# A change to a kernel

A Trainium2 kernel in raw Bass. Each change is traced through the code before it is run; then its result is given, and at the end why.

## The inputs

From the reference program:

~~~python
kernel_name = 'mk_lm_tower_d2_tok_ids768_r4_9cca65'
~~~

The reference program's inputs, by name, type and shape:

~~~text
x: int32 [4, 1024]
L0_tok_embed_matrix: float32 [50257, 192]
L0_attn_W_in: float32 [192, 384]
L0_attn_conv_w: float32 [192, 1, 3]
L0_attn_conv_b: float32 [192]
L0_attn_B: float32 [192, 8]
L0_attn_C: float32 [192, 8]
L0_attn_D: float32 [192]
L0_attn_W_out: float32 [192, 192]
L0_ffn_g1: float32 [192]
L0_ffn_b1: float32 [192]
L0_ffn_g2: float32 [192]
L0_ffn_b2: float32 [192]
L0_ffn_Wr: float32 [192]
L0_ffn_br: float32 []
L0_ffn_Wq: float32 [192, 192]
L0_ffn_bq: float32 [192]
L0_ffn_Wk: float32 [192, 192]
L0_ffn_bk: float32 [192]
L0_ffn_Wv: float32 [192, 192]
L0_ffn_bv: float32 [192]
L0_ffn_Wo: float32 [192, 192]
L0_ffn_bo: float32 [192]
L0_ffn_Wm: float32 [192, 192]
L0_ffn_bm: float32 [192]
L0_ffn_W1: float32 [192, 768]
L0_ffn_bf1: float32 [768]
L0_ffn_W2: float32 [768, 192]
L0_ffn_bf2: float32 [192]
L1_attn_w_attn: float32 [192, 576]
L1_attn_b_attn: float32 [576]
L1_attn_w_proj: float32 [192, 192]
L1_attn_b_proj: float32 [192]
L1_attn_w_mem: float32 [192, 384]
L1_attn_b_mem: float32 [384]
L1_attn_w_alpha: float32 [384, 192]
L1_attn_b_alpha: float32 [192]
L1_attn_memory_features: float32 [1, 100, 192]
L1_ffn_w1: float32 [768, 192]
L1_ffn_g1: float32 [192]
L1_ffn_w2: float32 [192, 768]
L1_ffn_g2: float32 [768]
~~~

## The kernel

This version passes the check below. Parts that the changes do not touch are left out, as marked.

~~~python
from contextlib import ExitStack
import concourse.bass as bass
from concourse import mybir
F32 = mybir.dt.float32
BF16 = mybir.dt.bfloat16
I32 = mybir.dt.int32
ALU = mybir.AluOpType
ACT = mybir.ActivationFunctionType
AX = mybir.AxisListType
P = 128
D = 192
CH = 96
# ... lines 13 to 15 left out
T = L // P
HT = T // 2
HALF = 512
# ... lines 19 to 30 left out
MAGIC = 12582912.0
# ... lines 32 to 68 left out
def build(nc, A, out):
    ctx = ExitStack()
    with ctx:
        def sb(name, shape, dt=F32):
            return ctx.enter_context(nc.sbuf_tensor(name, shape, dt))
# ... lines 74 to 104 left out
        g1bc = sb("g1bc", [P, D])
# ... lines 106 to 129 left out
        R1 = acc_out[0:CH, :, :]
        junkg = acc_out[:, :, :].rearrange("p a n -> p (a n)")[:, 0:F]
        acc_mem = sb("acc_mem", [P, HALF])
        junk2 = sb("junk2", [P, P])
        vsum = junk2[:, 0:4 * VC].rearrange("p (t d) -> p t d", t=4)
        nmp = sb("nmp", [P, T, 2])
        nm = sb("nm", [P, T, 2])
# ... lines 137 to 142 stand in the diff
        for x in range(2):
            o = Slot()
            slots.append(o)
            o.x = x
            nx = str(x)
            o.s = {n: sem("s_" + n + nx) for n in OWN}
            o.X = sb("X" + nx, [P, T, D])
            o.U = sb("U" + nx, [P, T, D])
            o.HS = sb("HS" + nx, [P, T, D])
# ... lines 152 to 167 left out
            o.HG = R[:, 0:HT * F].rearrange("p (t f) -> p t f", t=HT)
            o.PSEL = Er[:, x * W0:(x + 1) * W0].rearrange("p (t n) -> p t n", t=T)
            low, mid = Er[:, x * 1792:x * 1792 + 768], Er[:, x * 1792 + 768:x * 1792 + 1792]
            o.XQ = low.bitcast(BF16).rearrange("p (t d) -> p t d", t=T)
            o.XQT = mid[0:CH, :].bitcast(BF16).rearrange("p (c n) -> p c n", c=2)
            o.e2 = mid[:, 0:768].rearrange("p (i t d) -> p i t d", i=2, t=2)
# ... lines 174 to 182 left out
            flat = o.X[0:QP, 0:3, :].rearrange("p t d -> p (t d)")
            o.sum0 = flat[:, 0:24 * VC].rearrange("p (n d) -> p n d", d=VC)
            o.rec0 = o.X[0:QP, 3, 0:24]
            o.st = sb("st" + nx, [P, T, 6])
            o.mv = sb("mv" + nx, [P, T, 2])
            o.rn = sb("rn" + nx, [P, T])
            o.rnn = sb("rnn" + nx, [P, T])
# ... lines 190 to 197 left out
            o.amax = sb("amax" + nx, [P, T])
            o.qsc = sb("qsc" + nx, [P, T])
# ... lines 200 to 207 left out
            o.D2 = [o.O, o.S]
# ... lines 209 to 214 left out
        memt = Er[0:CH + 1, 0:2 * MS].rearrange("p (c n) -> p c n", c=2)
        memn = Er[0:MS, 256:256 + D]
        w1q = Er[:, 512:512 + 768].bitcast(BF16).rearrange("p (t d) -> p t d", t=T)
        w2q = Er[:, 1280:1280 + 768].bitcast(BF16).rearrange("p (t f) -> p t f", t=2)
        splm = Er[0:CH, 2048:2048 + 3 * MSP].bitcast(BF16).rearrange("p (a c n) -> p a c n", a=3, c=2)
        wmem = slots[0].XT
        w1 = slots[0].X[:, 0:FC, :]
# ... lines 222 to 228 stand in the diff
        ovw = out.rearrange("(q x) (a t p) d -> x a q p t d", x=2, a=2, p=P)
        def cm(w, p=CH):
            return w.rearrange("(c p) n -> p c n", p=p)
        def heads_of(scr, c):
            return scr[c * CH:(c + 1) * CH, :, :].rearrange("d j n -> (d j) n").rearrange("(h q) n -> q h n", q=KP)
        def at(p, o, count, n):
            return p * (2 * count) + (o.x * count + n)
# ... lines 236 to 257 left out
        def _(sp):
# ... lines 259 to 279 left out
            load(g1bc[:], A["L1_ffn_g1"].partition_broadcast(P))
# ... lines 281 to 287 left out
            def spread_parts(dst, src, same, done):
                for part, (j0, j1) in enumerate(SAME_Q):
                    parts = src[:, part:part + 1, :].to_broadcast([src.shape[0], j1 - j0, src.shape[2]]) if same else src[:, 0:j1 - j0, :]
# ... lines 291 to 310 left out
            def heads1(p, o, heads):
                for h in heads:
# ... lines 313 to 317 left out
                    else:
                        sp.wait_ge(s["stile"], p * NSTEP + STEPS * (m - KRING) + 9)
# ... lines 320 to 322 left out
            for p in range(NPAIR):
# ... lines 324 to 345 left out
                for half in range(2):
                    for o in slots:
                        sp.wait_ge(o.s["outs"], p * 4 + 2 * half + 2)
                        sp.dma_start(ovw[o.x, half][p], o.HS[:, HT * half:HT * half + HT, :]).then_inc(o.s["stored"], 16)
# ... lines 350 to 354 left out
        def _(g):
            k = [0]
            def link(ins):
                k[0] += 1
                ins.then_inc(s["plink"], 1)
                g.wait_ge(s["plink"], k[0])
# ... lines 361 to 386 left out
            def rsqrt(o, dst, src, eps, h=slice(0, T)):
                link(g.tensor_scalar(o.tp[:, h], src, eps, None, ALU.add))
                return g.tensor_tensor(dst, o.tp[:, h], neghalf[:, h], ALU.pow)
            def inverse_deviation(p, o, n, second=None):
                g.wait_ge(o.s["stats"], p * 5 + n + 1)
                ins = rsqrt(o, o.rn[:], o.mv[:, :, 1], LN_EPS)
# ... lines 393 to 396 left out
                link(g.tensor_tensor(o.tp[:], o.mv[:, :, 1], o.rn[:], ALU.mult))
                link(g.tensor_tensor(o.rnn[:], o.tp[:], o.rn[:], ALU.mult))
                link(rsqrt(o, o.rnn[:], o.rnn[:], second))
                g.tensor_tensor(o.rnn[:], o.rnn[:], o.rn[:], ALU.mult).then_inc(o.s["rstd"], 1)
            def gather(p, o):
                for t in range(T):
                    b = 2 * p + o.x
                    g.indirect_dma_start(o.U[:, t, :], None, A["L0_tok_embed_matrix"][:],
# ... lines 405 to 408 left out
            for p in range(NPAIR):
                if p:
                    g.wait_ge(s["stile"], p * NSTEP)
# ... lines 412 to 422 left out
                for half in range(2):
                    for o in slots:
                        h = slice(HT * half, HT * half + HT)
                        g.wait_ge(o.s["hss"], p * 8 + HT * half + HT)
                        link(g.tensor_scalar(o.tp[:, h], o.ss[:, h], 1.0 / F, None, ALU.mult))
                        rsqrt(o, o.rn[:, h], o.tp[:, h], RMS_EPS, h).then_inc(o.s["hrms"], 1)
        @block.tensor
        def _(pe):
# ... lines 431 to 460 left out
            def turn(p, o, job, src, ready):
                for i in range(4):
# ... lines 463 to 465 left out
                    pe.wait_ge(o.s["evac"], p * 28 + 4 * job + i + 1)
                    for t in range(4):
                        ins = nc.tensor.transpose(o.D2[i % 2][0:CH, t * P:(t + 1) * P], src[:, 4 * half + t, c * CH:(c + 1) * CH], ident[:])
                    ins.then_inc(o.s["turned"], 1)
            def turn_norm(p, o, job):
                turn(p, o, job, o.X, [(o.s["xnorm"], p * 8 + 2 * job + 1), (o.s["xnorm"], p * 8 + 2 * job + 2)])
            def evacuated(p, o, job):
                pe.wait_ge(o.s["evac"], p * 28 + 4 * job + 4 + 2)
# ... lines 474 to 487 left out
            def values(p, o, use, w, off):
                banks = (o.R2, o.D2)[use]
# ... lines 490 to 511 left out
            def outproj(p, o):
                pe.wait_ge(o.s["gated"], p * 2 + 2)
                for i in range(4):
                    if i >= 2:
                        pe.wait_ge(s["h1"], at(p, o, 4, i - 1))
                    for t in (2 * i, 2 * i + 1):
                        for c in range(2):
                            ins = nc.tensor.matmul(o.D2[i % 2][:, (t % 2) * D:(t % 2 + 1) * D], o.CUM[:, c, t * P:(t + 1) * P], wout[:, c, :],
# ... lines 520 to 529 left out
            def scores_row(p, o):
                pe.wait_ge(s["score"], at(p, o, 1, 1))
                pe.wait_ge(o.s["resid"], p * 14 + 4)
                for t in range(T):
                    ins = nc.tensor.transpose(o.ST[:, t * P:(t + 1) * P], o.sc[:, t:t + 1].to_broadcast([P, P]), ident[:])
                ins.then_inc(s["srow_turned"], 1)
                for j in range(3):
                    for t in range(T):
                        lhs = o.X[:, t, j * CH:(j + 1) * CH] if j < 2 else ones[:, 0:CH]
                        ins = nc.tensor.matmul(o.O[0:CH, 16 + j:17 + j], lhs, o.sc[:, t:t + 1], start=t == 0, stop=t == T - 1)
                ins.then_inc(s["pooled"], 1)
            def pick(p, o):
                pe.wait_ge(s["picks"], at(p, o, 2, 2))
                for c in range(2):
                    for t in range(T):
                        ins = nc.tensor.matmul(o.S[0:CH, c * 2 * QP:(c + 1) * 2 * QP], o.X[:, t, c * CH:(c + 1) * CH], o.PSEL[:, t, :],
# ... lines 546 to 551 left out
            def premix(p, o):
                pe.wait_ge(s["mixin"], at(p, o, 2, 2))
                for i in range(4):
                    if i >= 2:
                        pe.wait_ge(s["precopied"], at(p, o, 4, i - 1))
                    for t in (2 * i, 2 * i + 1):
                        for c in range(2):
                            r = CH + c
                            ins = nc.tensor.matmul(o.D2[i % 2][:, (t % 2) * D:(t % 2 + 1) * D], o.XT[0:r, c, t * P:(t + 1) * P], wm[0:r, c, :], start=c == 0, stop=c == 1)
                    ins.then_inc(s["premixed"], 1)
            def turn_rank(p, o):
                pe.wait_ge(o.s["resid"], p * 14 + 6)
                for t in range(T):
                    ins = nc.tensor.transpose(o.ST[:, t * P:(t + 1) * P], o.rank[:, t:t + 1].to_broadcast([P, P]), ident[:])
# ... lines 566 to 679 left out
            def mix(p, o):
                pe.wait_ge(s["pt"], at(p, o, 1, 1))
                pe.wait_ge(s["atts"], at(p, o, 1, 1))
                for i in range(4):
                    if i >= 2:
                        pe.wait_ge(s["merged"], at(p, o, 4, i - 1))
                    for t in (2 * i, 2 * i + 1):
                        for q in range(2):
                            ins = nc.tensor.matmul(o.D2[i % 2][:, (t % 2) * D:(t % 2 + 1) * D], o.PT[0:QC, q, t * P:(t + 1) * P], o.ATS[0:QC, q, :], start=q == 0, stop=q == 1)
                    ins.then_inc(s["mixed"], 1)
# ... lines 690 to 700 left out
            def back(p, o, half):
                pe.wait_ge(o.s["gelu"], p * 12 + FC * (half + 1))
                for i in (2 * half, 2 * half + 1):
                    if i >= 2:
                        pe.wait_ge(o.s["h2"], p * 4 + i - 1)
                    for t in (2 * i, 2 * i + 1):
                        d = o.D2[i % 2][:, (t % 2) * D:(t % 2 + 1) * D]
                        for f in range(FC):
                            nc.tensor.matmul(d, o.hid[:, f, t % HT * P:(t % HT + 1) * P], wf2[:, f, :], start=f == 0, stop=False)
# ... lines 710 to 753 left out
            def attention(p):
# ... lines 755 to 767 left out
                def scores(h, j):
                    i = h * STEPS + j
                    k = h % KRING
                    pe.wait_ge(s["exps"], p * NSTEP + i + 1)
# ... lines 772 to 782 left out
                    ins.then_inc(s["stile"], 1)
                def weigh(h, run):
                    half, first = run // 2, STEPS * h + 2 * run
                    pe.wait_ge(s["exps"], p * NSTEP + first + 4)
# ... lines 787 to 792 left out
                    ins.then_inc(s["pv"], 2)
                def weigh_memory(h):
                    i = STEPS * h + 8
                    pe.wait_ge(s["exps"], p * NSTEP + i + 3)
# ... lines 797 to 800 left out
                    ins.then_inc(s["pv"], 1)
# ... lines 802 to 844 left out
            def alphas(p, o):
                evacuated(p, o, 5)
                for i in range(4):
                    if i >= 2:
                        pe.wait_ge(s["alphae"], at(p, o, 4, i - 1))
                    for t in (2 * i, 2 * i + 1):
                        d = o.D2[i % 2][:, (t % 2) * D:(t % 2 + 1) * D]
# ... lines 852 to 855 left out
                    ins.then_inc(s["alpha"], 1)
            def fused(p, o):
                evacuated(p, o, 6)
                for i in range(4):
                    if i >= 2:
                        pe.wait_ge(s["h3"], at(p, o, 4, i - 1))
                    for t in (2 * i, 2 * i + 1):
                        for c in range(2):
                            r = CH + c
                            ins = nc.tensor.matmul(o.D2[i % 2][:, (t % 2) * D:(t % 2 + 1) * D], o.XT[0:r, c, t * P:(t + 1) * P], wpr[0:r, c, :], start=c == 0, stop=c == 1)
                    ins.then_inc(s["fproj"], 1)
# ... lines 867 to 873 stand in the diff
                    for t in range(4):
                        ins = nc.tensor.transpose(sb16[0:CH, t * P:(t + 1) * P], o.XQ[:, 4 * half + t, c * CH:(c + 1) * CH], identb[:])
                    ins.then_inc(s["qturned"], 1)
            def bit_up(p, o, t):
                if t == 0:
                    pe.wait_ge(s["qcopied"], at(p, o, 4, 4))
                else:
                    pe.wait_ge(o.s["bgelu"], p * 8 + t)
                for n0, n1 in ((0, HALF), (HALF, F)):
                    for c in range(2):
                        ins = nc.tensor.matmul(o.ST[:, n0:n1], o.XQT[:, c, t * P:(t + 1) * P], wb1[:, c, n0:n1], start=c == 0, stop=c == 1)
                ins.then_inc(o.s["bhid"], 1)
# ... lines 886 to 900 left out
            for p in range(NPAIR):
# ... lines 902 to 951 left out
                for o in slots:
                    whole = (s["reduced"], p * NUNITS + NUNITS + 2)
                    turn(p, o, 4, o.U, [whole, whole])
                    turn(p, o, 5, o.X, [whole, whole])
                for o in slots:
                    alphas(p, o)
                for o in slots:
                    turn(p, o, 6, o.U, [(s["fusedx"], at(p, o, 4, 2)), (s["fusedx"], at(p, o, 4, 4))])
                for o in slots:
# ... lines 961 to 967 stand in the diff
                    for o in slots:
                        turn_hidden(p, o, t)
                    if t < HT:
                        for o in slots:
                            bit_up(p, o, t + HT)
                    for o in slots:
                        bit_down(p, o, t)
        @block.scalar
        def _(act):
            A_ = nc.scalar.activation
# ... lines 978 to 980 left out
            A_(memt[0:CH, :, :], S[0][0:CH, 0:2 * P].rearrange("p (c n) -> p c n", c=2)[:, :, 0:MS], ACT.Copy).then_inc(s["pa"], 1)
            act.wait_ge(s["pp"], 3)
            A_(splm[:, 0, :, 0:MS], S[1][0:CH, 0:2 * P].rearrange("p (c n) -> p c n", c=2)[:, :, 0:MS], ACT.Copy).then_inc(a.s["hi"], 1)
            act.wait_ge(s["pp"], 4)
            A_(vm[:, :, 0:DH], ST[0][0:MS, 0:D].rearrange("p (h d) -> p h d", h=H), ACT.Copy).then_inc(s["pa"], 1)
            act.wait_ge(s["pd"], 1)
            A_(splm[:, 1, :, 0:MS], R1[:, 0, 0:2 * MSP].rearrange("p (c n) -> p c n", c=2)[:, :, 0:MS], ACT.Copy).then_inc(s["pa"], 1)
            act.wait_ge(s["pp"], 6)
            A_(wb1[:, 0, :], ST[1][0:CH, 0:HALF].bitcast(BF16)[:, 0:F], ACT.Copy)
            A_(wb1[:, 1, :], ST[1][0:CH, HALF:2 * HALF].bitcast(BF16)[:, 0:F], ACT.Copy)
            A_(wb2[:, 0:3, :], ST[0][:, 0:HALF].bitcast(BF16)[:, 0:3 * D].rearrange("p (f d) -> p f d", f=3), ACT.Copy).then_inc(a.s["evac"], 2)
            A_(wb2[:, 3:6, :], ST[0][:, HALF:2 * HALF].bitcast(BF16)[:, 0:3 * D].rearrange("p (f d) -> p f d", f=3), ACT.Copy).then_inc(z.s["evac"], 2)
            def evac(p, o, job, dst, scale=None, bias=None):
                for i in range(4):
                    half, c = i // 2, i % 2
                    act.wait_ge(o.s["turned"], p * 28 + 4 * job + i + 1)
                    d = dst[0:CH, c, half * HALF:(half + 1) * HALF]
                    if scale is None:
                        ins = A_(d, o.D2[i % 2][0:CH, :], ACT.Copy)
                    else:
                        ins = A_(d, o.D2[i % 2][0:CH, :], ACT.Identity, scale=cols[:, c, scale:scale + 1], bias=cols[:, c, bias:bias + 1])
                    ins.then_inc(o.s["evac"], 1)
            def cut(p, o, group, pieces, width):
                def mid(i):
                    act.wait_ge(o.s["resid"], p * 14 + i + 1)
                    A_(pieces[i - group][:, 1, :], R1[:, i % 2, 0:width], ACT.Copy).then_inc(o.s["mid"], 1)
                for i in range(group, group + len(pieces)):
                    act.wait_ge(o.s["proj"], p * 14 + i + 1)
                    A_(pieces[i - group][:, 0, :], o.R2[i % 2][0:CH, 0:width], ACT.Copy).then_inc(o.s["hi"], 1)
# ... lines 1010 to 1012 left out
            def precopy(p, o):
                act.wait_ge(s["picks"], at(p, o, 2, 2))
                for i in range(4):
                    act.wait_ge(s["premixed"], at(p, o, 4, i + 1))
                    for t in (2 * i, 2 * i + 1):
                        ins = A_(o.U[:, t, :], o.D2[i % 2][:, (t % 2) * D:(t % 2 + 1) * D], ACT.Copy, scale=o.notsel[:, t:t + 1])
                    ins.then_inc(s["precopied"], 1)
            def rank_row(p, o):
# ... lines 1021 to 1023 left out
                A_(o.rrow[0:QC, :], o.ST[0:QC, :], ACT.Copy).then_inc(s["rank_copied"], 1)
            def vcopy(p, o, use):
                banks = (o.R2, o.D2)[use]
                for i in range(4):
                    act.wait_ge(o.s["vproj"], p * 8 + 4 * use + i + 1)
                    A_(o.V[:, 2 * i:2 * i + 2, :, 0:DH], banks[i % 2][:, 0:2 * D].rearrange("p (t h d) -> p t h d", t=2, h=H), ACT.Copy).then_inc(o.s["vcopied"], 1)
            def inproj(p, o, c):
                for i in range(4):
                    n, half = 4 * c + i, i % 2
                    act.wait_ge(o.s["inproj"], p * 8 + n + 1)
                    if i < 2:
                        A_(o.XC[:, c, 2 + half * HALF:2 + (half + 1) * HALF], o.R2[n % 2][0:CH, :], ACT.Copy).then_inc(o.s["inproj_out"], 1)
                    else:
                        if c == 1:
                            act.wait_ge(o.s["gated"], p * 2 + 1)
                        A_(o.Z[:, half * HALF:(half + 1) * HALF], o.R2[n % 2][0:CH, :], ACT.Silu).then_inc(o.s["inproj_out"], 1)
            def conv(p, o, c):
                act.wait_ge(o.s["conv"], p * 2 + c + 1)
                A_(o.Y1, o.Y1, ACT.Silu).then_inc(o.s["silu"], 1)
            def selected(p):
                base = p * ROWS
                def mcopy0(g):
                    act.wait_ge(s["mturned"], base + g + 1)
                    rows = slots[g * GROUP // H].QS0[KP:KP + 2, g * GROUP % H:g * GROUP % H + GROUP, :]
                    A_(rows[:, :, 0:P], MT[KP:KP + 2, 0:GROUP * P].rearrange("p (h n) -> p h n", h=GROUP), ACT.Copy)
                    A_(rows[:, :, P:2 * QP], MT[KP:KP + 2, GROUP * P:(GROUP + 1) * P].rearrange("p (h n) -> p h n", h=GROUP), ACT.Copy).then_inc(s["mcopied"], 1)
                def sums0(g):
# ... lines 1051 to 1053 left out
                    A_(acc0[:, g % 2, :], PV[:, 0:3 * 2 * QP], ACT.Copy).then_inc(s["acc0"], 1)
                mcopy0(0)
                for n in range(3 * HEADS):
# ... lines 1057 to 1060 left out
                    A_(E0[:, h % RING0, i * 6 * QP:i * 6 * QP + w], ring4[n % 4][:, 0:w], ACT.Exp, scale=float(DH) ** -0.5).then_inc(s["ex0"], 1)
# ... lines 1062 to 1066 left out
            def attention(p):
                base = p * ROWS + GROUPS
                def out_sums(h, part):
                    act.wait_ge(s["pv"], p * NSTEP + RING + STEPS * h + (4, 8, 9)[part])
                    if part < 2:
                        if h:
                            act.wait_ge(s["units"], p * NUNITS + UNIT_AT["ctx", h - 1, part] + 1)
                        A_(acc_out[:, part, :], PV[:, :], ACT.Copy).then_inc(s["accout"], 1)
                    else:
                        if h:
                            act.wait_ge(s["units"], p * NUNITS + UNIT_AT["ctxm", h - 1, 0] + 1)
                        A_(acc_mem[0:2 * VW, :], PV[0:2 * VW, :], ACT.Copy).then_inc(s["accout"], 1)
                def mcopy(h):
                    act.wait_ge(s["mturned"], base + h + 1)
                    A_(QS[KP:KP + 4, h % KRING, :], S3b[RING_AT["row", h, 0] % SBANKS][KP:KP + 4, :], ACT.Copy).then_inc(s["mcopied"], 1)
                mcopy(0)
                for i in range(NSTEP):
                    h, j = i // STEPS, i % STEPS
                    g = i % RING
                    act.wait_ge(s["stile"], p * NSTEP + i + 1)
                    act.wait_ge(s["pv"], p * NSTEP + i + 1)
                    if j < 8:
                        A_(E[:, g, :], ST[i % 2][:, :], ACT.Exp).then_inc(s["exps"], 1)
                    else:
                        A_(E[0:MS, g, :], ST[i % 2][0:MS, :], ACT.Exp).then_inc(s["exps"], 1)
# ... lines 1092 to 1096 left out
                        out_sums(h - 1, 1 + j // 2)
                out_sums(HEADS - 1, 1)
                out_sums(HEADS - 1, 2)
            def gelu(p, o, half):
                if half:
                    act.wait_ge(o.s["ffn"], p * 4 + 2)
                for f in range(FC):
# ... lines 1104 to 1109 stand in the diff
                    act.wait_ge(o.s["hquant"], p * 8 + t - HT + 1)
                A_(o.HG[:, t % HT, :], o.ST[:, 0:F], ACT.Gelu, scale=o.gsc[:, t:t + 1]).then_inc(o.s["bgelu"], 1)
                act.wait_ge(o.s["bgelu"], p * 8 + t + 1)
                A_(junkg, o.HG[:, t % HT, :], ACT.Square, accum_out=o.ss[:, t:t + 1]).then_inc(o.s["hss"], 1)
            act.wait_ge(s["mw"], 96)
            for p in range(NPAIR):
                for o in slots:
# ... lines 1117 to 1124 left out
                for o in slots:
                    act.wait_ge(s["logit"], at(p, o, 1, 1))
                    A_(o.sc1[:], o.O[:, 0:T], ACT.Exp, scale=-1.0).then_inc(s["expz"], 1)
                    cut(p, o, 0, pieces_k0(o), HALF)
                for o in slots:
                    act.wait_ge(s["srow_turned"], at(p, o, 1, 1))
                    A_(o.srow, o.ST[:, :], ACT.Copy).then_inc(s["srow_copied"], 1)
                for o in slots:
                    vcopy(p, o, 0)
                for o in slots:
                    act.wait_ge(s["gathersel"], at(p, o, 1, 1))
                    for c in range(2):
                        A_(o.NTS[0:CH, c, :], o.S[0:CH, c * 2 * QP:(c + 1) * 2 * QP], ACT.Identity, scale=cols[:, c, 2:3], bias=cols[:, c, 3:4]).then_inc(s["nts"], 1)
# ... lines 1138 to 1144 left out
                for o in slots:
                    act.wait_ge(s["ctxt"], at(p, o, 1, 1))
                    A_(o.CXT[0:CH, :, :], o.R2[0][0:CH, 0:4 * QP].rearrange("p (c n) -> p c n", c=2), ACT.Copy).then_inc(s["ctxtc"], 1)
                for o in slots:
                    act.wait_ge(s["att"], at(p, o, 1, 1))
                    A_(o.ATS[:, :, :], o.R2[1][0:QP, 0:2 * D].rearrange("p (q d) -> p q d", q=2), ACT.Copy).then_inc(s["atts"], 1)
# ... lines 1151 to 1164 left out
                    cut(p, o, 10, pieces_1(o), HALF)
                attention(p)
                for o in slots:
                    evac(p, o, 4, o.XT)
                    evac(p, o, 5, o.BT)
                for o in slots:
                    for i in range(4):
# ... lines 1172 to 1186 stand in the diff
                    for o in slots:
                        act.wait_ge(o.s["hturned"], p * 8 + t + 1)
                        if t >= 2:
                            act.wait_ge(o.s["bout"], p * 8 + t - 1)
                        A_(o.HQT[:, t % 2, :], o.S.bitcast(BF16)[:, 0:F], ACT.Copy).then_inc(o.s["hcopied"], 1)
                    if t < HT:
                        for o in slots:
                            bit_gelu(p, o, t + HT)
        @block.vector
        def _(ve):
            v = nc.vector
            k = [0]
            def link(ins):
# ... lines 1200 to 1205 stand in the diff
            v.memset(rec[:, 0:2], 0.0).then_inc(s["ex0"], 4)
            v.memset(rec[:, 2:4], 0.0).then_inc(s["exps"], 2)
            v.memset(rec[:, 4:6], 0.0).then_inc(s["pv"], RING)
            v.memset(rec[:, 6:8], 0.0).then_inc(s["pv0"], RING0)
            for o in slots:
                v.memset(o.rnn[:], 0.0).then_inc(o.s["stored"], 32)
                link(v.memset(o.V[:], 0.0))
# ... lines 1213 to 1223 left out
            link(v.tensor_tensor(bmat[:], bmat[:], cmat[:], ALU.mult))
            link(v.tensor_reduce(cols[:, :, 6], bmat[:], AX.X, ALU.add))
# ... lines 1226 to 1228 left out
            v.tensor_tensor(res, kmem, splm[:, 0, :, 0:MS], ALU.subtract).then_inc(s["pd"], 1)
            ve.wait_ge(s["pa"], 3)
            v.tensor_tensor(splm[:, 2, :, 0:MS], res, splm[:, 1, :, 0:MS], ALU.subtract).then_inc(s["pd"], 1)
            v.tensor_reduce(wsum[:, 0:1], w1, AX.XY, ALU.add, apply_absolute_value=True)
            v.tensor_reduce(wsum[0:CH, 1:2], w2, AX.XY, ALU.add, apply_absolute_value=True).then_inc(s["pd"], 1)
            ve.wait_ge(s["pp"], 5)
            link(v.tensor_scalar(wsinv[:], PV[:, 0:2], 1.0 / (D * F), 1e-5, ALU.mult, ALU.max))
            link(v.reciprocal(wscale[:], wsinv[:]))
            for w, q, n, c in ((w1, w1q[:, 0:FC, :], P, 0), (w2, w2q[0:CH, :, :], CH, 1)):
                link(v.tensor_scalar(w, w, wscale[0:n, c:c + 1], MAGIC, ALU.mult, ALU.add))
                link(v.tensor_scalar(w, w, MAGIC, -1.0, ALU.subtract, ALU.max))
# ... lines 1240 to 1243 left out
            def stats(p, o, src):
                for t in range(T):
                    ins = v.bn_stats(o.st[:, t, :], src[:, t, :])
                link(ins)
                v.memset(rec[:, 0:1], 0.0)
                for t in range(T):
                    ins = v.bn_aggr(o.mv[:, t, :], o.st[:, t, :])
                ins.then_inc(o.s["stats"], 1)
            def normalise(p, o, n, src, scale):
                ve.wait_ge(o.s["rstd"], p * 5 + n + 1)
                for t in range(T):
                    ins = v.tensor_scalar(o.X[:, t, :], src[:, t, :], o.mv[:, t, 0:1], scale[:, t:t + 1], ALU.subtract, ALU.mult)
                    if t % 4 == 3:
                        ins.then_inc(o.s["xnorm"], 1)
            def cut(p, o, group, pieces, width, between=None):
                def low(i):
                    d = pieces[i - group]
                    ve.wait_ge(o.s["mid"], p * 14 + i + 1)
                    v.tensor_tensor(d[:, 2, :], R1[:, i % 2, 0:width], d[:, 1, :], ALU.subtract).then_inc(o.s["lo"], 1)
# ... lines 1263 to 1266 left out
                for i in range(group, group + len(pieces)):
# ... lines 1268 to 1271 left out
                    v.tensor_tensor(R1[:, i % 2, 0:width], o.R2[i % 2][0:CH, 0:width], d[:, 0, :], ALU.subtract).then_inc(o.s["resid"], 1)
# ... lines 1273 to 1277 left out
            def convolve(p, o, c):
# ... lines 1279 to 1281 left out
                link(v.tensor_scalar(o.Y1, o.XC[:, c, 2:L + 2], convw[:, c, 2:3], cols[:, c, 0:1], ALU.mult, ALU.add))
                link(v.scalar_tensor_tensor(out=o.Y1, in0=o.XC[:, c, 1:L + 1], scalar=convw[:, c, 1:2], in1=o.Y1, op0=ALU.mult, op1=ALU.add))
                v.scalar_tensor_tensor(out=o.Y1, in0=o.XC[:, c, 0:L], scalar=convw[:, c, 0:1], in1=o.Y1, op0=ALU.mult, op1=ALU.add).then_inc(o.s["conv"], 1)
            def gate(p, o, c):
                ve.wait_ge(o.s["silu"], p * 2 + c + 1)
                link(v.tensor_tensor_scan(o.CUM[:, c, :], o.Y1, o.Y1, 0.0, ALU.add, ALU.bypass))
                link(v.tensor_scalar(o.Y1, o.Y1, cols[:, c, 1:2], None, ALU.mult))
                link(v.scalar_tensor_tensor(out=o.CUM[:, c, :], in0=o.CUM[:, c, :], scalar=cols[:, c, 6:7], in1=o.Y1, op0=ALU.mult, op1=ALU.add))
                ve.wait_ge(o.s["inproj_out"], p * 8 + 4 * c + 4)
                v.tensor_tensor(o.CUM[:, c, :], o.CUM[:, c, :], o.Z, ALU.mult).then_inc(o.s["gated"], 1)
            def rank_tokens(p, o):
                ve.wait_ge(s["srow_copied"], at(p, o, 1, 1))
                for t in range(T):
                    v.tensor_scalar(junkr[:, 0:L - t * P], o.srow[:, t * P:L], o.sc[:, t:t + 1], 0.0, ALU.is_lt, ALU.add, accum_out=o.cnt[:, 0, t:t + 1])
                    if t > 0:
                        v.tensor_scalar(junkr[:, L - t * P:L], o.srow[:, 0:t * P], o.sc[:, t:t + 1], 0.0, ALU.is_le, ALU.add, accum_out=o.cnt[:, 1, t:t + 1])
                    link(v.scalar_tensor_tensor(out=junk2[:], in0=o.srow[:, t * P:(t + 1) * P], scalar=o.sc[:, t:t + 1], in1=earlier[:], op0=ALU.is_equal, op1=ALU.mult,
                                                accum_out=o.cnt[:, 2, t:t + 1]))
                link(v.tensor_tensor(o.rank[:], o.cnt[:, 0, :], o.cnt[:, 1, :], ALU.add))
                v.tensor_tensor(o.rank[:], o.rank[:], o.cnt[:, 2, :], ALU.add).then_inc(s["picks"], 1)
# ... lines 1302 to 1306 left out
            def pool_tokens(p, o):
                pool3 = o.pool3
                ve.wait_ge(s["pooled"], at(p, o, 1, 1))
                link(v.tensor_scalar(pool3[:, 0:1], o.O[0:CH, 18:19], 1e-6, None, ALU.add))
                link(v.reciprocal(pool3[:, 1:2], pool3[:, 0:1]))
                link(v.tensor_scalar(pool3[:, 2:5], o.O[0:CH, 16:19], pool3[:, 1:2], None, ALU.mult))
                link(v.tensor_tensor(pool3[:, 5:7], pool3[:, 2:4], cols[:, :, 2], ALU.mult))
                for c in range(2):
                    link(v.scalar_tensor_tensor(out=pool3[:, 5 + c:6 + c], in0=cols[:, c, 3:4], scalar=pool3[:, 4:5], in1=pool3[:, 5 + c:6 + c], op0=ALU.mult, op1=ALU.add))
            def mix_in(p, o):
                ve.wait_ge(o.s["vproj"], p * 8 + 4)
                link(v.reciprocal(o.back[:], o.rnn[:]))
                v.tensor_tensor(o.back[:], o.back[:], o.rn[:], ALU.mult)
                for c in range(2):
                    v.scalar_tensor_tensor(out=o.XT[0:CH, c, :], in0=o.srow[0:CH, :], scalar=o.pool3[:, 5 + c:6 + c], in1=o.XT[0:CH, c, :],
                                           op0=ALU.mult, op1=ALU.add).then_inc(s["mixin"], 1)
            def chain(base, h, rows, tiles, kinds):
                if h > 0:
                    ve.wait_ge(s["rowmax"], base + h)
                link(v.tensor_reduce(nm[0:rows, 0:tiles, 0:1], nmp[0:rows, 0:tiles, :], AX.X, ALU.max, negate=True))
                link(v.tensor_copy(nms[0:rows, h % 2, 0:tiles, 0:kinds, 0], nm[0:rows, 0:tiles, 0:kinds]))
                v.tensor_tensor(nms[0:rows, h % 2, 0:tiles, 0:kinds, 1], nm[0:rows, 0:tiles, 0:kinds], nms[0:rows, h % 2, 0:tiles, 0:kinds, 0],
                                ALU.subtract).then_inc(s["rowmax"], 1)
            def selected(p):
                base = p * ROWS
                def divide(o, r):
                    ve.wait_ge(s["ctxr"], p * 6 + 3 * o.x + r + 1)
                    src = SUMS0[o.x][r][0:QP, :].rearrange("p (n d) -> p n d", d=VP)
                    link(v.tensor_reduce(o.sum0[:, 8 * r:8 * r + 8, :], src.rearrange("p n (a d) -> p n d a", a=2)[:, :, 0:VC, :], AX.X, ALU.add))
                    link(v.reciprocal(o.rec0[:, 8 * r:8 * r + 8], o.sum0[:, 8 * r:8 * r + 8, DH]))
                    for n in range(4 * r, 4 * r + 4):
                        g, j, q = n // 6, n // 2 % 3, n % 2
                        dst = o.CX[:, q, :].rearrange("p (g j a d) -> p g j a d", g=2, j=3, a=2)[:, g, j, :, :]
                        ins = v.tensor_tensor(dst, o.sum0[:, 2 * n:2 * n + 2, 0:DH], o.rec0[:, 2 * n:2 * n + 2].unsqueeze(2).to_broadcast([QP, 2, DH]), ALU.mult)
                    ins.then_inc(s["ctxn"], 1)
                def aside(o, n):
                    if n < T:
                        if n == 0:
                            ve.wait_ge(s["precopied"], at(p, o, 4, 4))
                        v.scalar_tensor_tensor(out=o.U[:, n, :], in0=o.X[:, n, :], scalar=o.back[:, n:n + 1], in1=o.U[:, n, :], op0=ALU.mult, op1=ALU.add)
# ... lines 1347 to 1352 left out
                for g in range(GROUPS):
                    for x in range(MAXIMA0):
                        n = MAXIMA0 * g + x
                        ve.wait_ge(s["units0"], p * MAXIMA0 * GROUPS + n + 1)
                        v.tensor_reduce(nmp[:, x // 2, x % 2:x % 2 + 1], S[n % 2][:, :], AX.X, ALU.max).then_inc(s["reduced0"], 1)
# ... lines 1358 to 1367 left out
            def merge(p, o):
                for i in range(4):
                    ve.wait_ge(s["mixed"], at(p, o, 4, i + 1))
                    v.tensor_tensor(o.U[:, 2 * i:2 * i + 2, :], o.D2[i % 2][:, 0:2 * D].rearrange("p (t d) -> p t d", t=2), o.U[:, 2 * i:2 * i + 2, :], ALU.add).then_inc(s["merged"], 1)
                ve.wait_ge(s["merged"], at(p, o, 4, 4))
                stats(p, o, o.U)
            def add(o, i, done):
                v.tensor_tensor(o.HS[:, 2 * i:2 * i + 2, :], o.D2[i % 2][:, 0:2 * D].rearrange("p (t d) -> p t d", t=2), o.HS[:, 2 * i:2 * i + 2, :], ALU.add).then_inc(done, 1)
            def ffn(p, o, half):
                for i in (2 * half, 2 * half + 1):
                    ve.wait_ge(o.s["ffn"], p * 4 + i + 1)
                    add(o, i, o.s["h2"])
            def unit(p, what):
# ... lines 1381 to 1387 left out
                if kind == "ctx":
# ... lines 1389 to 1392 left out
                    link(v.tensor_reduce(vsum, src[:, :, 0:VC, :], AX.X, ALU.add))
                    link(v.reciprocal(rec[:, 0:4], vsum[:, :, DH]))
                    v.tensor_tensor(o.U[:, 4 * u:4 * u + 4, cols_h], vsum[:, :, 0:DH], rec[:, 0:4].unsqueeze(2).to_broadcast([P, 4, DH]), ALU.mult).then_inc(s["reduced"], 1)
                elif kind == "ctxm":
# ... lines 1397 to 1399 left out
                    dst = o.X[:, :, cols_h].rearrange("p (a t) d -> p t a d", a=NH)
                    inv = rec[:, 4:12].rearrange("p (t a) -> p t a", t=4)
                    link(v.reciprocal(inv, src[:, :, :, DH]))
                    v.tensor_tensor(dst, src[:, :, :, 0:DH], inv.unsqueeze(3).to_broadcast([P, 4, NH, DH]), ALU.mult).then_inc(s["reduced"], 1)
                elif u < 16:
                    v.tensor_reduce(nmp[:, u // 2, u % 2:u % 2 + 1], bank, AX.X, ALU.max).then_inc(s["reduced"], 1)
                else:
# ... lines 1407 to 1409 left out
                    v.tensor_reduce(nm[:, j:j + 4, 1], bank[:, 0:4 * MSP].rearrange("p (t n) -> p t n", t=4)[:, :, 0:MS], AX.X, ALU.max,
                                    negate=True).then_inc(s["reduced"], 1)
                if kind == "max" and u == SCORE_UNITS - 1:
                    ve.wait_ge(s["reduced"], p * NUNITS + n + 3)
                    ve.wait_ge(s["mturned"], base + max(h - 1, 0))
                    chain(base, h, P, T, 2)
            def attention(p):
# ... lines 1417 to 1445 stand in the diff
                link(v.tensor_reduce(o.amax[:, t:t + 1], o.HG[:, t % HT, :], AX.X, ALU.max, apply_absolute_value=True))
            def scales(p, o, half):
                h = slice(HT * half, HT * half + HT)
                ve.wait_ge(o.s["hrms"], p * 2 + half + 1)
                link(v.tensor_tensor(o.amax[:, h], o.amax[:, h], o.rn[:, h], ALU.mult))
                link(v.tensor_scalar(o.qinv[:, h], o.amax[:, h], 1e-5, 1.0 / 127.0, ALU.max, ALU.mult))
                link(v.reciprocal(o.qsc[:, h], o.qinv[:, h]))
                link(v.tensor_tensor(o.qsc[:, h], o.qsc[:, h], o.rn[:, h], ALU.mult))
                link(v.tensor_scalar(o.gsc2[:, h], o.qinv[:, h], wsinv[:, 1:2], None, ALU.mult))
            def quantise_hidden(p, o, t):
                link(v.tensor_scalar(o.HG[:, t % HT, :], o.HG[:, t % HT, :], o.qsc[:, t:t + 1], MAGIC, ALU.mult, ALU.add))
                if t >= 2:
                    ve.wait_ge(o.s["hturned"], p * 8 + t - 1)
                v.tensor_scalar(o.HQ[:, (t % 2) * F:(t % 2 + 1) * F], o.HG[:, t % HT, :], MAGIC, None, ALU.subtract).then_inc(o.s["hquant"], 1)
            def store(p, o, i):
                ve.wait_ge(o.s["bout"], p * 8 + 2 * i + 2)
                for t in (2 * i, 2 * i + 1):
                    ins = v.scalar_tensor_tensor(out=o.HS[:, t, :], in0=o.O[:, (t % 2) * D:(t % 2 + 1) * D], scalar=o.gsc2[:, t:t + 1], in1=o.HS[:, t, :],
                                                 op0=ALU.mult, op1=ALU.add)
                ins.then_inc(o.s["outs"], 1)
            for p in range(NPAIR):
                for o in slots:
                    ve.wait_ge(o.s["gathered"], p * 128 + 128)
                    stats(p, o, o.U)
                for o in slots:
                    normalise(p, o, 0, o.U, o.rn)
# ... lines 1472 to 1476 left out
                for o in slots:
                    ve.wait_ge(o.s["stored"], p * 32 + 32)
                    for i in range(4):
                        ve.wait_ge(s["outproj"], at(p, o, 4, i + 1))
                        v.tensor_tensor(o.HS[:, 2 * i:2 * i + 2, :], o.D2[i % 2][:, 0:2 * D].rearrange("p (t d) -> p t d", t=2), o.U[:, 2 * i:2 * i + 2, :], ALU.add).then_inc(s["h1"], 1)
                    ve.wait_ge(s["h1"], at(p, o, 4, 4))
                    stats(p, o, o.HS)
                for o in slots:
                    normalise(p, o, 1, o.HS, o.rnn)
                for o in slots:
                    ve.wait_ge(s["expz"], at(p, o, 1, 1))
                    link(v.tensor_scalar(o.sc1[:], o.sc1[:], 1.0, None, ALU.add))
                    v.reciprocal(o.sc[:], o.sc1[:]).then_inc(s["score"], 1)
# ... lines 1490 to 1501 left out
                for o in slots:
                    normalise(p, o, 2, o.U, o.rn)
                    link(v.tensor_tensor(o.HS[:], o.HS[:], o.U[:], ALU.add))
                for half in range(2):
                    for o in slots:
                        ffn(p, o, half)
                        if half:
                            ve.wait_ge(o.s["h2"], p * 4 + 4)
                            stats(p, o, o.HS)
                for o in slots:
                    normalise(p, o, 3, o.HS, o.rn)
                for o in slots:
                    cut(p, o, 6, pieces_1(o), HALF)
                for o in slots:
                    def between(i, p=p, x=o.x):
                        for what in FIRST_AT[4 * x + i - 10]:
                            unit(p, what)
# ... lines 1519 to 1554 stand in the diff
        'L0_ffn_bf1', 'L0_ffn_W2', 'L0_ffn_bf2', 'L1_attn_w_attn', 'L1_attn_b_attn', 'L1_attn_w_proj', 'L1_attn_b_proj',
        'L1_attn_w_mem', 'L1_attn_b_mem', 'L1_attn_w_alpha', 'L1_attn_b_alpha', 'L1_attn_memory_features', 'L1_ffn_w1',
        'L1_ffn_g1', 'L1_ffn_w2', 'L1_ffn_g2']
def kernel(**inputs):
    import numpy as _np
    import concourse.bacc as _bacc
    from concourse import mybir as _mybir
# ... lines 1562 to 1572 left out
~~~

## The check

Each version is built for the chip and then run in the instruction-level simulator with its race detector on. The run must end, and the outputs must be finite and agree with the reference within bounds. A version can fail by a data race, a semaphore race, a deadlock, NaN or inf, wrong values, a read of memory that it has not written, or a refusal by the build. The simulator fills memory that was never written with NaN and refuses most reads of bytes that still belong to an earlier tile. The race detector takes semaphore waits and drains, with what follows from them, as order. Queue order serves between TensorE's matmuls and transposes, except in the row-tile case below; on another engine it does not order a compute instruction's write after an earlier compute instruction's read, whatever the distance. It also counts as data races, when nothing orders them, two engines on one PSUM bank and 32-partition quadrant, reads included; two matmuls from different row tiles of one tiling mode into one bank and quadrant; and two Pool instructions in which different Q7 cores both read or both write the same 16 partitions, the cores being counted from each operand's start partition. A wait on an engine's compute instruction covers its earlier compute instructions. Most reads of SBUF or PSUM bytes last written under another tensor's name are refused, padding included.

## Change 1, to the kernel above

~~~diff
--- before.py
+++ after.py
@@ -137,6 +137,7 @@
         nms = sb("nms", [P, 2, T, 2, 2], BF16)
         rec = sb("rec", [P, 2 * T])
         wsum = sb("wsum", [P, 2])
+        unmagic = sb("unmagic", [P, 1])
         OWN = """gathered stats rstd xnorm turned evac inproj inproj_out conv silu gated proj hi resid mid lo vproj vcopied
             hidden gelu ffn h2 bhid bgelu hss hrms hquant hturned hcopied bout outs stored kw0 kw1 qw0 qw1""".split()
         slots = []
@@ -222,7 +223,7 @@
         w2 = slots[0].R[0:CH, 0:2 * F].rearrange("p (t f) -> p t f", t=2)
         names = """qones loaded consts tokens outproj h1 logit expz score srow_turned srow_copied picks rank_turned rank_copied premixed precopied pt gathersel nts
             units0 reduced0 units reduced rowmax mturned mcopied acc0 ctxr accout st0 ex0 pv0 ctxn ctxt ctxtc att atts
-            pooled mixin mixed merged stile exps pv alpha alphae fusedx fproj h3 quant qturned qcopied
+            pooled mixin mixed merged stile exps pv alpha alphae fusedx fproj h3 scaled quant qturned qcopied
             vlink plink filled pp pa pd kr0 kr1 kr2 kr3 qr0 qr1 qr2 qr3 q0w q0r mw mr""".split()
         s = {n: sem("s_" + n) for n in names}
         block = ctx.enter_context(nc.Block())
@@ -867,7 +868,7 @@
             def turn_quant(p, o):
                 for i in range(4):
                     half, c = i // 2, i % 2
-                    pe.wait_ge(s["quant"], at(p, o, 8, 4 * half + 4))
+                    pe.wait_ge(s["quant"], at(p, o, 2, half + 1))
                     if i >= 2:
                         pe.wait_ge(s["qcopied"], at(p, o, 4, i - 1))
                     sb16 = o.D2[i % 2].bitcast(BF16)
@@ -961,7 +962,8 @@
                     fused(p, o)
                 for o in slots:
                     turn_quant(p, o)
-                for t in range(HT):
+                    bit_up(p, o, 0)
+                for t in range(1, HT):
                     for o in slots:
                         bit_up(p, o, t)
                 for t in range(T):
@@ -1104,6 +1106,15 @@
                     i = half * FC + f
                     act.wait_ge(o.s["hidden"], p * 12 + i + 1)
                     A_(o.hid[:, f, :], o.R2[i % 2], ACT.Gelu).then_inc(o.s["gelu"], 1)
+            def unscale(p, o):
+                for half in range(2):
+                    act.wait_ge(s["scaled"], at(p, o, 2, half + 1))
+                    A_(o.XQ[:, HT * half:HT * half + HT, :], o.X[:, HT * half:HT * half + HT, :], ACT.Identity, scale=1.0, bias=unmagic[:, 0:1]).then_inc(s["quant"], 1)
+            def qcopy(p, o):
+                for i in range(4):
+                    half, c = i // 2, i % 2
+                    act.wait_ge(s["qturned"], at(p, o, 4, i + 1))
+                    A_(o.XQT[:, c, half * HALF:(half + 1) * HALF], o.D2[i % 2][0:CH, :].bitcast(BF16)[:, 0:HALF], ACT.Copy).then_inc(s["qcopied"], 1)
             def bit_gelu(p, o, t):
                 act.wait_ge(o.s["bhid"], p * 8 + t + 1)
                 if t >= HT:
@@ -1172,15 +1183,16 @@
                         act.wait_ge(s["alpha"], at(p, o, 4, i + 1))
                         if i >= 2:
                             act.wait_ge(s["fusedx"], at(p, o, 4, i - 1))
-                        A_(o.e2[:, i % 2, :, :], o.D2[i % 2][:, 0:2 * D].rearrange("p (t d) -> p t d", t=2), ACT.Exp, scale=-1.0).then_inc(s["alphae"], 1)
+                        A_(o.e2[:, i % 2, :, :], o.D2[i % 2][:, 0:2 * D].rearrange("p (t d) -> p t d", t=2), ACT.Sigmoid).then_inc(s["alphae"], 1)
                 for o in slots:
                     evac(p, o, 6, o.XT)
-                for o in slots:
-                    for i in range(4):
-                        half, c = i // 2, i % 2
-                        act.wait_ge(s["qturned"], at(p, o, 4, i + 1))
-                        A_(o.XQT[:, c, half * HALF:(half + 1) * HALF], o.D2[i % 2][0:CH, :].bitcast(BF16)[:, 0:HALF], ACT.Copy).then_inc(s["qcopied"], 1)
-                for t in range(HT):
+                unscale(p, a)
+                qcopy(p, a)
+                unscale(p, z)
+                bit_gelu(p, a, 0)
+                qcopy(p, z)
+                bit_gelu(p, z, 0)
+                for t in range(1, HT):
                     for o in slots:
                         bit_gelu(p, o, t)
                 for t in range(T):
@@ -1200,6 +1212,7 @@
                 k[0] += 1
                 ins.then_inc(s["vlink"], 1)
                 ve.wait_ge(s["vlink"], k[0])
+            v.memset(unmagic[:], -MAGIC)
             v.memset(nmp[:], 0.0).then_inc(s["reduced"], 2)
             v.memset(nm[:], 0.0).then_inc(s["reduced0"], 2)
             v.memset(nms[:].rearrange("p a t c d -> p (a t c d)"), 0.0).then_inc(s["mcopied"], 1)
@@ -1417,29 +1430,36 @@
                 for what in ALL_UNITS[SCORE_UNITS:]:
                     unit(p, what)
                 ve.wait_ge(s["reduced"], p * NUNITS + NUNITS + 2)
+            def differ(p, o):
+                ve.wait_ge(o.s["turned"], p * 28 + 24)
+                for i in range(4):
+                    own, mem = o.U[:, 2 * i:2 * i + 2, :], o.X[:, 2 * i:2 * i + 2, :]
+                    ins = v.tensor_tensor(own, own, mem, ALU.subtract)
+                link(ins)
             def fuse(p, o):
                 for i in range(4):
                     ve.wait_ge(s["alphae"], at(p, o, 4, i + 1))
                     e = o.e2[:, i % 2, :, :]
                     own, mem = o.U[:, 2 * i:2 * i + 2, :], o.X[:, 2 * i:2 * i + 2, :]
-                    v.tensor_scalar(e, e, 1.0, None, ALU.add)
-                    link(v.tensor_tensor(own, own, mem, ALU.subtract))
-                    link(v.reciprocal(e, e))
                     link(v.tensor_tensor(own, own, e, ALU.mult))
                     v.tensor_tensor(own, own, mem, ALU.add).then_inc(s["fusedx"], 1)
+            def centre(p, o):
+                ve.wait_ge(o.s["stats"], p * 5 + 5)
+                for t in range(T):
+                    ins = v.scalar_tensor_tensor(out=o.X[:, t, :], in0=o.HS[:, t, :], scalar=o.mv[:, t, 0:1], in1=g1bc[:], op0=ALU.subtract, op1=ALU.mult)
+                link(ins)
+                link(v.tensor_reduce(o.amax[:], o.X[:], AX.X, ALU.max, apply_absolute_value=True))
             def quantise(p, o):
                 ve.wait_ge(o.s["rstd"], p * 5 + 5)
-                for t in range(T):
-                    ins = v.tensor_scalar(o.X[:, t, :], o.HS[:, t, :], o.mv[:, t, 0:1], o.rnn[:, t:t + 1], ALU.subtract, ALU.mult)
-                link(ins)
-                link(v.tensor_tensor(o.X[:], o.X[:], g1bc[:].unsqueeze(1).to_broadcast([P, T, D]), ALU.mult))
-                link(v.tensor_reduce(o.amax[:], o.X[:], AX.X, ALU.max, apply_absolute_value=True))
+                link(v.tensor_tensor(o.amax[:], o.amax[:], o.rnn[:], ALU.mult))
                 link(v.tensor_scalar(o.qinv[:], o.amax[:], 1e-5, 1.0 / 127.0, ALU.max, ALU.mult))
                 v.tensor_scalar(o.gsc[:], o.qinv[:], wsinv[:, 0:1], None, ALU.mult)
                 link(v.reciprocal(o.qsc[:], o.qinv[:]))
+                link(v.tensor_tensor(o.qsc[:], o.qsc[:], o.rnn[:], ALU.mult))
                 for t in range(T):
-                    link(v.tensor_scalar(o.X[:, t, :], o.X[:, t, :], o.qsc[:, t:t + 1], MAGIC, ALU.mult, ALU.add))
-                    v.tensor_scalar(o.XQ[:, t, :], o.X[:, t, :], MAGIC, None, ALU.subtract).then_inc(s["quant"], 1)
+                    ins = v.tensor_scalar(o.X[:, t, :], o.X[:, t, :], o.qsc[:, t:t + 1], MAGIC, ALU.mult, ALU.add)
+                    if t % HT == HT - 1:
+                        ins.then_inc(s["scaled"], 1)
             def spread(p, o, t):
                 ve.wait_ge(o.s["hss"], p * 8 + t + 1)
                 link(v.tensor_tensor(o.HG[:, t % HT, :], o.HG[:, t % HT, :], g2bc[:], ALU.mult))
@@ -1519,36 +1539,45 @@
                     cut(p, o, 10, pieces_1(o), HALF, between)
                 attention(p)
                 for o in slots:
+                    differ(p, o)
+                for o in slots:
                     fuse(p, o)
-                for o in slots:
+                def h3(o):
                     for i in range(4):
                         ve.wait_ge(s["fproj"], at(p, o, 4, i + 1))
                         add(o, i, s["h3"])
                     ve.wait_ge(s["h3"], at(p, o, 4, 4))
-                    stats(p, o, o.HS)
-                for o in slots:
-                    quantise(p, o)
+                def both(job, *n):
+                    for o in slots:
+                        job(p, o, *n)
+                h3(a)
+                stats(p, a, a.HS)
+                h3(z)
+                centre(p, a)
+                quantise(p, a)
+                stats(p, z, z.HS)
+                centre(p, z)
+                quantise(p, z)
                 for t in range(HT):
-                    for o in slots:
-                        spread(p, o, t)
-                for o in slots:
-                    scales(p, o, 0)
-                for t in range(HT):
-                    for o in slots:
-                        quantise_hidden(p, o, t)
-                    for o in slots:
-                        spread(p, o, t + HT)
-                    if t % 2 == 1:
-                        for o in slots:
-                            store(p, o, t // 2)
-                for o in slots:
-                    scales(p, o, 1)
-                for t in range(HT, T):
-                    for o in slots:
-                        quantise_hidden(p, o, t)
-                    if t % 2 == 1:
-                        for o in slots:
-                            store(p, o, t // 2)
+                    both(spread, t)
+                both(scales, 0)
+                both(quantise_hidden, 0)
+                both(quantise_hidden, 1)
+                both(spread, 4)
+                both(quantise_hidden, 2)
+                both(spread, 5)
+                both(store, 0)
+                both(quantise_hidden, 3)
+                both(spread, 6)
+                both(spread, 7)
+                both(store, 1)
+                both(scales, 1)
+                both(quantise_hidden, 4)
+                both(quantise_hidden, 5)
+                both(quantise_hidden, 6)
+                both(store, 2)
+                both(quantise_hidden, 7)
+                both(store, 3)
 _INS = ['x', 'L0_tok_embed_matrix', 'L0_attn_W_in', 'L0_attn_conv_w', 'L0_attn_conv_b', 'L0_attn_B', 'L0_attn_C', 'L0_attn_D',
         'L0_attn_W_out', 'L0_ffn_g1', 'L0_ffn_b1', 'L0_ffn_g2', 'L0_ffn_b2', 'L0_ffn_Wr', 'L0_ffn_br', 'L0_ffn_Wq', 'L0_ffn_bq',
         'L0_ffn_Wk', 'L0_ffn_bk', 'L0_ffn_Wv', 'L0_ffn_bv', 'L0_ffn_Wo', 'L0_ffn_bo', 'L0_ffn_Wm', 'L0_ffn_bm', 'L0_ffn_W1',
~~~

### Trace

**Step 1, the hunks in order.**
- SBUF: `unmagic` [P,1] fp32 is added.
- Semaphores: `scaled` is added, and `quant` stays.
- PE `turn_quant`: waits `quant` at count 2 instead of 8.
- PE order: `bit_up(p, o, 0)` follows each slot's `turn_quant`; the loop then runs t=1..3.
- ACT: new `unscale` (X to XQ, bias `unmagic`) and `qcopy` (D2 to XQT).
- ACT: alphas use Sigmoid into `e2`. The tail order is unscale a, qcopy a, unscale z, gelu a0, qcopy z, gelu z0.
- Vector setup: memset of `unmagic`.
- Vector: `differ`, `fuse`, `centre` and `quantise` are rewritten over U, X, e2, amax, qsc.
- Vector tail: slots are skewed, and spread, quantise_hidden and store are reordered.

**Step 2, resources.** Names now count 19+18+16+18 = 71, and OWN counts 36, twice: 72. That gives 143 semaphores against the 256 on the core, of which some are reserved. In SBUF `unmagic` itself holds 4 bytes per partition; the total cannot be formed. `a` and `z` already appear as `a.s["hi"]` and `z.s["evac"]`; their definition is left out.

**Step 3, `unmagic`.** Its memset has no increment. Could ACT read it first? `act.wait_ge(s["scaled"], at(p, o, 2, half + 1))` waits on a much later Vector instruction, which covers the memset. The bias is a [P,1] SBUF pointer, which ACTIVATE accepts. The Trainium skill's ScalarE page gives scale and bias as one single-rounding FMA; X holds MAGIC+n with |n| near 127 at most, so X-MAGIC is exact, and bf16 holds it exactly.

**Step 4, `differ`.** It overwrites U, which PE transposes in job 4. It waits `turned` >= p*28+24. Job 4 ends at 20 and job 5 at 24, so both reads are done. X is only read. `link(ins)` on i=3 covers i=0..2 before `fuse`. Can `differ(z)` starve anyone? PE turns 4 and 5 of both slots need only `reduced`, already incremented, and ACT's evacuations, which precede the alphas. No cycle arises.

**Step 5, `fuse` and e2.** Sigmoid(x) equals the old 1/(1+exp(-x)), and U = (U-X)*e+X is unchanged. ACT writes e2[0] again at i=2 after `fusedx` n=1. That increment sits on the add, issued after the linked multiply that read e2[0]. At i=3, n=2 frees e2[1]. Bank check for turn 6: slot a's D2[0] still holds alpha i=2, and `fusedx` 2 alone does not prove that it was read. But `alphas(z)` at i=2 waits `alphae` p*8+5, past all four of a. For z, turn 6 of a at i=2 waits `evac` 27 against 26 available, so it needs ACT's first job-6 evacuation, issued after every alpha activation. Both banks are free.

**Step 6, h3 and stats.** Order is h3(a), stats(a), h3(z). The `h3` count runs p*8+1..4, then 5..8, still monotone. `fused(z)` at i=2 waits 5, which h3(z) supplies; stats(a) waits on nothing from PE. Stats of z come after `quantise(a)`, which waits a's `rstd` 5. If Pool asked for z's stats before a's, this would hang. The Pool call order for n=4 is left out; every printed loop takes slots a then z.

**Step 7, `centre`.** It reads mv after `stats` p*5+5, and HS after the `h3` wait. It overwrites X. Vector's own earlier reads of X in `fuse` need more than queue order: `fproj` follows turn 6, which waits `fusedx`, so they are complete. PE's read of X in job 5 precedes too. g1bc and HS both start at partition 0, so no quadrant mismatch arises. The final STT is linked before the reduction, and the reduction is linked as well.

**Step 8, `quantise` values.** Old: amax = max|(h-m)*rnn*g|. New: max|(h-m)*g|*rnn, with rnn positive as a product of inverse square roots. qinv and gsc are the same; qsc is multiplied by rnn. Only rounding differs. qinv is linked; the linked reciprocal covers unlinked gsc; the product into qsc is linked. The eight in-place writes of X touch distinct t. `scaled` rises at t=3 and t=7: a gets p*4+1,2 and z gets p*4+3,4, matching `at(p, o, 2, half+1)`.

**Step 9, `quant` and XQ.** Only the printed `unscale` increments it now: a 1,2 and z 3,4, matching PE's half+1 for i=0,1 and i=2,3. XQ a is Er 0..768, XQ z is 1792..2560; XQT a is 768..1792, overlapping e2 a. Is e2 a free? `scaled` follows Vector's last read of it. Next pair's rewrite of X follows `quant`, turn, `bout` and Vector's store, so ACT's read is ordered.

**Step 10, PSUM and the skewed start.** `turn_quant(a)` writes D2 of a after `quant`, hence after h3's reads. ACT then supplies qcopied a 4, PE runs up a0, and PE waits `quant` z. ACT issues unscale z before gelu a0, which needs `bhid` a 1. PE turns z, ACT qcopies z, PE runs up z0. No circular wait. HG a and junkg are written after `scaled` z, so h3 z and `fused(z)` are finished whatever they share. The junkg writes stay separated: waiting for z's Gelu covers a's Square.

**Step 11, Vector tail.** quantise_hidden(2) waits hturned 1, spread(4) waits hss 5, spread(5) waits hss 6.
- First trip: qh0 and qh1 fill both HQ slots. PE turns 0; ACT copies 0 and runs gelu 4, which needs hquant 1. Spread 4 proceeds.
- Middle: spread 5 needs turn 1 and gelu 5 with hquant 2, both supplied before store 0. Spread 7 needs turn 3, behind down 2. If down 2 waits on store 0's `outs` (lines left out), store 0 is already issued. Gelu 7 needs hquant 4, from qh3, issued before spread 6.
- Last: qh6 waits hturned 5, that is turn 4 after down 3. Store 2 needs bout 6, from downs 4 and 5, with store 1 done. Qh7 waits hturned 6; then store 3 needs bout 8.
HG slots: qh(t) precedes gelu t+4 through hquant, and spread(t+4) waits its hss. Scales 1 waits hrms 2, after hss 8.

**Step 12, weighing.** No printed line gives a fault. The riskiest new access is ACT's read of X and write of XQ; `act.wait_ge(s["scaled"], ...)` closes it, and PE's `quant` count agrees. The remaining risk is in left-out lines: Pool order, `bit_down` waits and the sharing in R and Er. The forecast is a pass.

Verdict before the run: it passes the check (chance of passing: 87 in 100).

### Result

The version passed the check. It also gave the right result on a Trainium2 chip.

## Why change 1 passed

A near version failed with a data race:

~~~text
RaceCondition: Single-core race (core 0)
READ(mv1) without proper synchronization with prior op WRITE(mv1) which is DVE instruction #1352, but this READ is only synchronized with DVE instructions through #1350.
Prior Instruction I-17548 : DVE BNStatsAggregate out=[dt.float32@mv1_set:[[16, 128], [1, 2]]] in=[dt.float32@st1_set:[[48, 128], [1, 6]]] 
[cut]
~~~

From that version to this one:

~~~diff
--- before.py
+++ after.py
@@ -1445,4 +1445,5 @@
                     v.tensor_tensor(own, own, mem, ALU.add).then_inc(s["fusedx"], 1)
             def centre(p, o):
+                ve.wait_ge(o.s["stats"], p * 5 + 5)
                 for t in range(T):
                     ins = v.scalar_tensor_tensor(out=o.X[:, t, :], in0=o.HS[:, t, :], scalar=o.mv[:, t, 0:1], in1=g1bc[:], op0=ALU.subtract, op1=ALU.mult)
~~~

The easy place to break is the new `centre`, which uses `o.mv[:, t, 0:1]` as its scalar on the engine that just wrote it. The last `bn_aggr` in `stats` raises `o.s["stats"]`, but Vector does not link it.

The earlier kernel was protected because `quantise` first waited on `rstd`. Pool raises that only after `g.wait_ge(o.s["stats"], p * 5 + n + 1)`. The change moves the read of `mv` ahead of the `rstd` wait. `ve.wait_ge(o.s["stats"], p * 5 + 5)` restores the order: 5 is the count after the pair's fifth `stats` call.

The near version lacks only that wait. Its message has a READ(mv1) synchronised through DVE #1350, while the write is #1352, a BNStatsAggregate. The reader is likely `centre(p, z)`, which directly follows `stats(p, z, z.HS)`. Slot a had cover: `h3(z)` lies between, and its wait on `s["h3"]` is on a later Vector add, which covers a's `bn_aggr`.

The deciding rule comes from the message: a same-engine read after write needs synchronisation. The Trainium skill's VectorE page agrees, saying the DRAIN does not make such a read safe. Whether the near version would read stale values on a chip was not run.

The trace in hindsight. The forecast was right. Step 7 decided it: "It reads mv after `stats` p*5+5", though it did not note that slot z depends on that wait while slot a is also covered by `h3(z)`. Step 6 rested on the left-out Pool call order and step 11 partly on left-out `bit_down` waits; the pass shows that neither hangs in the checked run. The sharing in R and Er, also partly left out, gave no race there.

To carry over. When a Vector read of a statistic is moved ahead of a wait on another engine that used to order it, check that a wait on the statistic's own increment or on that of a later Vector compute instruction, or a drain, comes before the read, for each slot separately.
